# A change to a kernel

A Trainium2 kernel in raw Bass. Each change is traced through the code before it is run; then its result is given, and at the end why.

## The inputs

From the reference program:

~~~python
kernel_name = 'mk_seq_preln_d1_jaxref_r8_ae5e54'
~~~

The reference program's inputs, by name, type and shape:

~~~text
L0_attn_x: float32 [4, 512, 128]
L0_attn_Wd_q_w: float32 [128, 64]
L0_attn_Wd_q_b: float32 [64]
L0_attn_Wu_q_w: float32 [64, 128]
L0_attn_Wu_q_b: float32 [128]
L0_attn_Wq_r_w: float32 [64, 128]
L0_attn_Wq_r_b: float32 [128]
L0_attn_Wk_r_w: float32 [128, 128]
L0_attn_Wk_r_b: float32 [128]
L0_attn_Wd_kv_w: float32 [128, 64]
L0_attn_Wd_kv_b: float32 [64]
L0_attn_Wu_k_w: float32 [64, 128]
L0_attn_Wu_k_b: float32 [128]
L0_attn_Wu_v_w: float32 [64, 128]
L0_attn_Wu_v_b: float32 [128]
L0_attn_Wo_w: float32 [128, 128]
L0_attn_Wo_b: float32 [128]
L0_ffn_Wr: float32 [128, 64]
L0_ffn_br: float32 [64]
L0_ffn_Wup: float32 [64, 128, 32]
L0_ffn_bup: float32 [64, 32]
L0_ffn_Wgate: float32 [64, 128, 32]
L0_ffn_bgate: float32 [64, 32]
L0_ffn_Wdown: float32 [64, 32, 128]
L0_ffn_bdown: float32 [64, 128]
~~~

## The kernel

This version passes the check below. Parts that the changes do not touch are left out, as marked.

~~~python
from contextlib import ExitStack
import concourse.bass as bass
from concourse import mybir
F32 = mybir.dt.float32
BF16 = mybir.dt.bfloat16
I32 = mybir.dt.int32
ALU = mybir.AluOpType
ACT = mybir.ActivationFunctionType
AX = mybir.AxisListType.X
P = 128
B, S, D = 4, 512, 128
NT = S // P
H, HD = 16, 8
LAT = 64
E, HE = 64, 32
GRP, TOPK = 64, 16
TOK = B * S
BUDGET = TOK // GRP * TOPK
HALF = TOK // 2
NB = HALF // GRP
RUN = S // 2
NE = E * HE // P
EPT = P // HE
SCALE = 1.0 / float(H + LAT + LAT) ** 0.5
EPS = 1e-5
QROWS = 48
MROWS = 2
KST = QROWS + MROWS
NPRE, NPOST = 9, 7
NQ = 4
UQ = 2 * NT
NQUAD = B * NQ
ST_LAG = 28
PV_LAG = 5
PT = 8
SORT = [(m, d) for m in (2 ** k for k in range(1, 11)) for d in [0] + [m >> j for j in range(2, 11) if m >> j]]
STAGES_RUN = sum(m <= 256 for m, _ in SORT)
STAGES_PAIR = sum(m <= 512 for m, _ in SORT)
SLOTS = 16 * NQUAD + ST_LAG + 2 * PV_LAG + 2
EARLY = 3 * NE
DIGITS = 8
WD, WKR, WKRS, WR, WO = 0, 128, 256, 384, 448
WUQ, WQR, WQRS = 0, 128, 256
WUK, WUV = 0, 128
CBD, CCQ, CAQ, CBQ, CCK, CAK, CBK, CUP, CGT = 0, 1, 2, 3, 4, 5, 6, 7, 23
KID, KCOS, KSIN = 0, 128, 640
KTRI, KBLK, KH01, KPAIR, KOTHER, KNEXT, KONE = 0, 128, 256, 384, 512, 640, 768
KEND = 896
def pre_base(b):
    return b * NPRE + max(b - 2, 0) * NPOST
def post_base(b):
    return min(b + 3, B) * NPRE + b * NPOST
def pre_slot(b, k):
    return 64 * (b - 1) + 8 + 3 * k if b else k - NPRE
POST_AT = [34, 37, 40, 43, 51, 54, 61]
def post_slot(b, k):
    return 64 * (b + 1) + POST_AT[k]
def nat_use(n):
    return n + max(0, (n + 12) // 16 - 1)
def mt_use(g):
    return min(16 * (g + 1) + 4, 16 * NQUAD) + g
def build(nc, x, wa, wb, cols, rows, wup, wgate, wdown, bdown, trig, cst, selc, kdig, out):
    ctx = ExitStack()
    with ctx:
        def sb(name, shape, dt=F32):
            return ctx.enter_context(nc.sbuf_tensor(name, shape, dt))
        def sem(name):
            return ctx.enter_context(nc.semaphore(name))
        parts_dram = nc.dram_tensor("parts_dram", (B, 2, 2, 3 * 8, 8 * S), BF16, kind="Internal").ap()
        wa_s = sb("wa_s", [P, 576])
        wb_s = sb("wb_s", [P, 384])
        cols_s = sb("cols_s", [P, 39])
        rows_s = sb("rows_s", [P, 320])
        wup_s = sb("wup_s", [P, NE * P])
        wgate_s = sb("wgate_s", [P, NE * P])
        wdown_s = sb("wdown_s", [P, NE, P])
        bdown_s = sb("bdown_s", [E, P])
        cst_s = sb("cst_s", [P, KEND])
        selc_s = sb("selc_s", [P, 8 * P])
        sel_s = sb("sel_s", [96, 8 * P], BF16)
        kdig_s = sb("kdig_s", [P, DIGITS, 16], I32)
        trig_s = sb("trig_s", [P, 1152])
        ident = trig_s[:, KID:KID + P]
# ... lines 84 to 112 left out
        scT = sb("scT", [P, HALF])
        ping = [sb("ping0", [P, HALF]), sb("ping1", [P, HALF])]
        pt_f = pt[:, :, :, :].rearrange("p a b t -> p (a b t)")
        other = pt_f[:, 0:HALF]
        kst_f = kst[:, :, :, :].rearrange("p a h t -> p (a h t)")
        fsp = kst_f[:, 0:3 * HALF].rearrange("p (c t) -> p c t", c=3)
        msf = kst_f[0:E, 3 * HALF:3 * HALF + 2 * TOK].bitcast(F32)
        fs = qst[0:96, :, :, :].rearrange("p a h t -> p (a h t)")[:, 0:2 * TOK].rearrange("p (a t) -> p a t", a=2)
        gsum = sb("gsum", [P, NB])
        gmin = sb("gmin", [P, NB])
# ... lines 123 to 136 left out
        vaug_f = vaug[:, :, :, :, :].rearrange("p a k h c -> p (a k h c)").rearrange("p (n t) -> p n t", t=S)
        act_s, u_s, h_s, yT = vaug_f[:, 0:2], vaug_f[:, 2:4], vaug_f[:, 4:7], vaug_f[:, 7]
        y_s = sb("y_s", [P, 2, NT, P])
        def tiles(flat, first, count):
            return [flat[:, S * k:S * k + S] for k in range(first, first + count)]
# ... lines 142 to 151 left out
        bank = [ctx.enter_context(nc.psum_tensor(f"bank{i}", [P, 512], F32)) for i in range(2)]
        stp = ctx.enter_context(nc.psum_tensor("stp", [P, 2, 2, S], F32))
        obank = ctx.enter_context(nc.psum_tensor("obank", [P, S], F32))
        misc = ctx.enter_context(nc.psum_tensor("misc", [P, 512], F32))
# ... lines 156 to 184 left out
        rmat_out = sem("rmat_out")
        fsp_ready = sem("fsp_ready")
        fs_ready = sem("fs_ready")
        gate_out = sem("gate_out")
        early_done = sem("early_done")
        den_done = sem("den_done")
        up_filled = sem("up_filled")
        gate_filled = sem("gate_filled")
        mask_filled = sem("mask_filled")
        silu_done = sem("silu_done")
        u_done = sem("u_done")
        h_done = sem("h_done")
        down_done = sem("down_done")
        yT_ready = sem("yT_ready")
        yt_filled = sem("yt_filled")
        y_ready = sem("y_ready")
# ... lines 201 to 204 left out
        def h2(q, g1):
            return 4 * (q // 2) + 2 * g1 + q % 2
        @block.sync
        def _(sp):
            sp.dma_start(xin[:, 0], x[0].rearrange("(p i) d -> p i d", i=NT)).then_inc(loaded_x[0], 16)
            for dst, src in ((trig_s[:, KCOS:], trig[:, KCOS:]), (rows_s[:, :], rows[0].partition_broadcast(P))):
                sp.dma_start(dst, src).then_inc(loaded_w, 16)
            for b in range(1, B):
                sp.dma_start(xin[:, b], x[b].rearrange("(p i) d -> p i d", i=NT)).then_inc(loaded_x[b], 16)
            for dst, src in ((wup_s[:, :], wup), (wgate_s[:, :], wgate),
                             (wdown_s[:, :, :], wdown.rearrange("p (n d) -> p n d", n=NE)),
                             (bdown_s[:, :], bdown), (selc_s[0:96, :], selc), (cst_s[:, :], cst),
                             (kdig_s[:, :, :], kdig.rearrange("p (s k) -> p s k", k=16))):
                sp.dma_start(dst, src).then_inc(loaded_ffn, 16)
            def stack(b):
                for a in range(2):
                    sp.wait_ge(parts_ready, 2 * b + a + 1)
                    for hp in range(2):
                        sp.dma_start(parts_dram[b, a, hp].rearrange("(c d) (h t) -> (d h) c t", c=3, h=8),
                                     parts[64 * hp:64 * hp + 64, a]).then_inc(parts_stored[b], 16)
                sp.wait_ge(parts_stored[b], 64)
                if b >= 2:
                    sp.wait_ge(st_filled, 32 * (b - 1))
                for hp in range(2):
                    for r0, reps in ((0, 3), (24, 2), (40, 1)):
                        src = parts_dram[b, 0, hp, 0:8 * reps]
                        r = 64 * hp + r0
                        sp.dma_start(qst[r:r + 8 * reps, b % 2], src.rearrange("r (h t) -> r h t", h=8))\
                          .then_inc(stacks_ready[b % 2], 16)
                    for c in range(6):
                        part = (0, 0, 0, 1, 1, 2)[c]
                        src = parts_dram[b, 1, hp, 8 * part:8 * part + 8]
                        r = 64 * hp + 8 * c
                        sp.dma_start(kst[r:r + 8, b % 2], src.rearrange("r (h t) -> r h t", h=8))\
                          .then_inc(stacks_ready[b % 2], 16)
            def mrows(g):
                b, q = divmod(g, NQ)
                sp.wait_ge(nat_free, mt_use(g) + 1)
                for p in range(MROWS):
                    for hp in range(2):
                        a = h2(q, 0)
                        r, m = 64 * hp + QROWS + p, 4 * p + 2 * hp
                        sp.dma_start(qst[r:r + 1, b % 2, a:a + 3:2, :], mts[m:m + 2, g % 2, :])\
                          .then_inc(mrows_ready[g % 2], 16)
            stack(0)
            for b in range(B):
                for q in range(NQ):
                    if q == 2 and b + 1 < B:
                        stack(b + 1)
                    mrows(NQ * b + q)
            sp.wait_ge(swap_in, 1)
            for k in range(2):
                sp.dma_start(other[64 * k:64 * k + 64, :], ping[0][64 - 64 * k:128 - 64 * k, :]).then_inc(swapped, 16)
            sp.wait_ge(fsp_ready, 3)
            for half in range(2):
                tok = msf.rearrange("e (b h t) -> e b h t", b=B, h=2)[:, :, half]
                sp.dma_start(tok, ping[0][64 * half:64 * half + 64, :].rearrange("e (b t) -> e b t", b=B))\
                  .then_inc(fs_ready, 16)
                for part in range(3):
                    for eg in range(2):
                        r = 64 * half + 32 * eg
                        tok = fs[32 * part:32 * part + 32, eg].rearrange("e (b h t) -> e b h t", b=B, h=2)[:, :, half]
                        sp.dma_start(tok, fsp[r:r + 32, part].rearrange("e (b t) -> e b t", b=B)).then_inc(fs_ready, 16)
            for blk in range(B):
                sp.wait_ge(y_ready, blk + 1)
                sp.dma_start(out[blk].rearrange("(p i) d -> p i d", i=NT), y_s[:, blk % 2])\
                  .then_inc(stored[blk % 2], 16)
            for k in range(2):
                sp.wait_ge(stored[k], 16 * B // 2)
        @block.gpsimd
        def _(pool):
            steps = [0]
            def link(ins):
                steps[0] += 1
                ins.then_inc(pool_step, 1)
                pool.wait_ge(pool_step, steps[0])
            def rsqrt(k):
                pool.wait_ge(var_ready, k + 1)
                pool.tensor_tensor(rstd[:, :], vare[:, :], half_neg[:, :], ALU.pow).then_inc(rstd_ready, 1)
            link(pool.memset(half_neg[:, :], -0.5))
            rsqrt(0)
            pool.memset(vaug[:, :, :, :, :], 0.0).then_inc(pool_step, 1)
            steps[0] += 1
            pool.memset(kst[:, :, :, :], 1.0).then_inc(vzero, 1)
            pool.wait_ge(pool_step, steps[0])
            v = vaug[:, :, :, :, :].rearrange("p a k (f j) c -> p (a k f) j c", j=2)
            for j in range(2):
                pool.memset(v[:, :, j, 16 * j + 8:16 * j + 9], 1.0).then_inc(vzero, 1)
            pool.wait_ge(loaded_w, 96)
            pool.tensor_copy(identb[:, :], ident).then_inc(consts_ready, 1)
            def split(b):
                for a in range(2):
                    pool.wait_ge(misc_free, pre_base(b) + 5 + 3 * a)
                    link(pool.tensor_tensor(rope[:, a, 2], rope[:, a, 2], rope[:, a, 1], ALU.add))
                    if b:
                        pool.wait_ge(parts_stored[b - 1], 64)
                    link(pool.tensor_copy(parts[:, a, 0], rope[:, a, 2]))
                    link(pool.tensor_tensor(rope[:, a, 1], rope[:, a, 2], parts[:, a, 0], ALU.subtract))
                    link(pool.tensor_copy(parts[:, a, 1], rope[:, a, 1]))
                    pool.tensor_tensor(parts[:, a, 2], rope[:, a, 1], parts[:, a, 1], ALU.subtract)\
                        .then_inc(parts_ready, 1)
            def residual(b):
                pool.wait_ge(loaded_x[b], 16)
                if b:
                    pool.wait_ge(misc_free, post_base(b - 1) + 4)
                pool.tensor_tensor(xbo[:, :, :], xin[:, b],
                                   rows_s[:, 128:256].unsqueeze(1).broadcast_to([P, NT, P]), ALU.add)\
                    .then_inc(xbo_ready, 1)
# ... lines 313 to 326 left out
            pool.wait_ge(loaded_ffn, 112)
            pool.tensor_copy(sel_s[:, :], selc_s[0:96, :]).then_inc(consts_ready, 1)
            pool.wait_ge(pv_done, NT * NQUAD)
            pool.wait_ge(parts_stored[B - 1], 64)
            pool.wait_ge(misc_free, post_base(B - 1) + NPOST)
            for t in range(EARLY):
                pool.wait_ge(silu_done, t + 1)
                pool.wait_ge(gate_out, t + 1)
                pool.tensor_tensor(early_u[t], act_s[:, t % 2], u_s[:, t % 2], ALU.mult).then_inc(early_done, 1)
        @block.scalar
        def _(act):
# ... lines 338 to 350 left out
            def post_task(b, k):
# ... lines 352 to 360 left out
                if k == 6:
                    act.wait_ge(misc_filled, base)
                    nc.scalar.activation(scT[:, RUN * b:RUN * b + RUN], misc[:, 0:RUN], ACT.Copy)\
                        .then_inc(misc_free, 1)
            def router_exp(b):
                act.wait_ge(logits_ready, b + 1)
                nc.scalar.activation(sc[:, :, :], sc[:, :, :], ACT.Exp).then_inc(rexp_ready, 1)
            def ffn_out(blk):
                act.wait_ge(down_done, NE * (blk + 1))
                if blk:
                    act.wait_ge(yt_filled, blk)
                nc.scalar.activation(yT, obank[:, :], ACT.Copy).then_inc(yT_ready, 1)
            for dst, src in ((trig_s[:, 0:KCOS], trig[:, 0:KCOS]), (wa_s[:, :], wa), (cols_s[:, :], cols), (wb_s[:, :], wb)):
                act.dma_start(dst, src).then_inc(loaded_w, 16)
# ... lines 375 to 377 left out
            for n in range(SLOTS + 64):
# ... lines 379 to 385 left out
                if (n - ST_LAG) % 2 == 0 and u % UQ == 2 and (u // UQ) % 2 == 0 and 0 < u // UQ <= NQUAD:
# ... lines 387 to 389 left out
                    if g >= NQ:
                        act.wait_ge(misc_filled, post_base(g // NQ - 1) + s + 1)
                    nc.scalar.activation(osb[:, s], obank[:, :], ACT.Copy).then_inc(o_out, 1)
                for b in range(1, B):
                    for k in range(2):
# ... lines 395 to 404 left out
            for t in range(B * NE):
                n = t % NE
                act.wait_ge(up_filled, t + 1)
                if t >= 2:
                    act.wait_ge(early_done, min(t - 1, EARLY))
                if t >= EARLY + 2:
                    act.wait_ge(u_done, t - 1 - EARLY)
                nc.scalar.activation(act_s[:, t % 2], bank[t % 2][:, :], ACT.Silu,
                                     bias=cols_s[:, CUP + n:CUP + n + 1]).then_inc(silu_done, 1)
                if t < EARLY:
                    act.wait_ge(gate_filled, t + 1)
                    nc.scalar.activation(u_s[:, t % 2], stp[:, 0, t % 2], ACT.Identity,
                                         bias=cols_s[:, CGT + n:CGT + n + 1]).then_inc(gate_out, 1)
                if t == EARLY - 1:
                    for blk in range(EARLY // NE - 1):
# ... lines 420 to 424 left out
        def _(pe):
            def tile_w(c):
                return wa_s[:, c:c + P]
# ... lines 428 to 450 left out
            def post_task(b, k):
                pe.wait_ge(misc_free, post_base(b) + k)
                if k in (0, 1):
                    pe.wait_ge(o_out, 2 * b + k + 1)
                    for i in range(NT):
                        last = nc.tensor.transpose(misc[:, P * i:P * i + P], osb[:, k, i::NT], ident)
                elif k == 2:
                    for i in range(NT):
                        last = nc.tensor.transpose(misc[:, P * i:P * i + P], ot[:, i], ident)
                elif k == 3:
                    for i in range(NT):
                        last = nc.tensor.matmul(misc[:, P * i:P * i + P], otT[:, i], tile_w(WO), start=True, stop=True)
                elif k == 4:
                    pe.wait_ge(xn2_ready, b + 1)
                    for i in range(NT):
                        last = nc.tensor.transpose(misc[:, P * i:P * i + P], xn[:, i], ident)
                elif k == 5:
                    for i in range(NT):
                        c = S * b + P * i
                        last = nc.tensor.matmul(misc[:, E * i:E * i + E], x2T[:, c:c + P], wa_s[:, WR:WR + E],
                                                start=True, stop=True)
                else:
                    pe.wait_ge(sc_ready, b + 1)
                    for i in range(NT):
                        r, c = 64 * (i // 2), P * (i % 2)
                        last = nc.tensor.matmul(misc[r:r + 64, c:c + P], sc[:, i], ident, start=True, stop=True)
                last.then_inc(misc_filled, 1)
            def nat(n):
                g, i = divmod(n, 16)
                b, q = divmod(g, NQ)
                t, g1, hp = i // 4, i // 2 % 2, i % 2
                if i == 0 and q == 0:
                    pe.wait_ge(stacks_ready[b % 2], 16 * 18 * (b // 2 + 1))
                use = nat_use(n)
                if use >= 2:
                    pe.wait_ge(nat_free, use - 1)
                r, h = 64 * hp, h2(q, g1)
                nc.tensor.matmul(bank[use % 2][:, :], qst[r:r + QROWS, b % 2, h, P * t:P * t + P],
                                 kst[r:r + QROWS, b % 2, h, :], start=True, stop=True).then_inc(nat_filled, 1)
            def max_rows(g):
                use = mt_use(g)
                pe.wait_ge(nat_free, use - 1)
                pe.wait_ge(mparts_ready, g + 1)
                o = bank[use % 2][0:4 * MROWS, 0:S // 2].bitcast(BF16)
                for t in range(NT):
                    last = nc.tensor.transpose(o[:, P * t:P * t + P],
                                               mpart[:, g % 2, t].rearrange("p a b -> p (a b)"), identb[:, :])
                last.then_inc(nat_filled, 1)
            def scores(u):
                g, k = divmod(u, UQ)
                b, q = divmod(g, NQ)
                kt, g1 = divmod(k, 2)
                if k == 0:
                    pe.wait_ge(mrows_ready[g % 2], 16 * 2 * MROWS * (g // 2 + 1))
# ... lines 505 to 507 left out
                for hp in range(2):
                    r = 64 * hp
                    last = nc.tensor.matmul(stp[:, u % 2, hp], kst[r:r + KST, b % 2, h, P * kt:P * kt + P],
                                            qst[r:r + KST, b % 2, h, :], start=True, stop=True)
                last.then_inc(st_filled, 1)
            def weigh(v):
                g, kt = divmod(v, NT)
                b, q = divmod(g, NQ)
                j = q % 2
                pe.wait_ge(exp_done, 2 * v + 2)
                if kt == 0:
                    pe.wait_ge(misc_free, pre_base(b) + NPRE)
                if kt == 0 and j == 0 and g:
                    pe.wait_ge(o_out, g // 2)
                for hp in range(2):
                    for g1 in range(2):
                        c = 32 * (2 * hp + g1)
                        last = nc.tensor.matmul(obank[c:c + 32, :], vaug[:, b % 2, kt, 8 * hp + h2(q, g1)],
                                                pt[:, (2 * v + g1) % PT, hp], start=(j == 0 and kt == 0),
                                                stop=(j == 1 and kt == NT - 1), tile_position=(0, c))
                last.then_inc(pv_done, 1)
            pe.wait_ge(loaded_w, 96)
# ... lines 530 to 533 left out
            for n in range(SLOTS + 64):
                if n < 16 * NQUAD:
                    nat(n)
                if n >= 16 and n % 16 == 3 and n // 16 <= NQUAD:
                    max_rows(n // 16 - 1)
                if (n - ST_LAG) % 2 == 0 and n >= ST_LAG:
                    u = (n - ST_LAG) // 2
                    if u < UQ * NQUAD:
                        scores(u)
                    if u >= PV_LAG and (u - PV_LAG) % 4 == 0 and u - PV_LAG < UQ * NQUAD:
                        weigh((u - PV_LAG) // 2)
                        weigh((u - PV_LAG) // 2 + 1)
                for b in range(1, B):
                    for k in range(NPRE):
                        if n == pre_slot(b, k):
                            pre_task(b, k)
                for b in range(B):
                    for k in range(NPOST):
                        if n == post_slot(b, k):
                            post_task(b, k)
            pe.wait_ge(loaded_ffn, 112)
            def up_gate(t):
                blk, n = divmod(t, NE)
                xb = x2T[:, S * blk:S * blk + S]
                if t >= 2:
                    pe.wait_ge(silu_done, t - 1)
                nc.tensor.matmul(bank[t % 2][:, :], wup_s[:, P * n:P * n + P], xb, start=True, stop=True)\
                    .then_inc(up_filled, 1)
                if t >= 2:
                    pe.wait_ge(gate_out, min(t - 1, EARLY))
                if t >= EARLY + 2:
                    pe.wait_ge(u_done, t - 1 - EARLY)
                nc.tensor.matmul(stp[:, 0, t % 2], wgate_s[:, P * n:P * n + P], xb, start=True, stop=True)\
                    .then_inc(gate_filled, 1)
            for t in range(EARLY):
                up_gate(t)
            def summed(k, jobs):
                pe.wait_ge(rmat_in, k + 1)
                for c, w, mat, rhs in jobs:
                    last = nc.tensor.matmul(misc[:, c:c + w], cst_s[:, mat:mat + P], rhs, start=True, stop=True)
                last.then_inc(rmat_out, 1)
            for s in range(DIGITS):
                summed(s, [(0, 16, KONE, cnt[:, :])])
            summed(DIGITS, [(0, 1, KONE, one[:, 0:1]), (1, NB, KTRI, eq[:, :]), (17, NB, KBLK, eq[:, :]),
                            (33, 1, KH01, one[:, 1:2])])
            pe.wait_ge(rmat_in, DIGITS + 2)
            nc.tensor.transpose(misc[0:1, 0:P], one[:, 4:5], ident).then_inc(rmat_out, 1)
            pe.wait_ge(rmat_in, DIGITS + 3)
            nc.tensor.transpose(misc[:, P:P + 1], trow[0:1, P:2 * P], ident[0:1, 0:1]).then_inc(rmat_out, 1)
            summed(DIGITS + 3, [(0, 2, KPAIR, one[:, 6:8]), (2, B, KOTHER, eqc[:, :]), (2 + B, B, KNEXT, eqc[:, :])])
            pe.wait_ge(fsp_ready, 3)
            for k in range(B * NT):
                b, i = divmod(k, NT)
                for half in range(2):
                    r = 64 * half
                    last = nc.tensor.matmul(misc[r:r + 64, k:k + 1], ping[0][:, RUN * b + i:RUN * b + RUN:NT],
                                            cst_s[:, KBLK + r:KBLK + r + 1], start=True, stop=True)
            last.then_inc(den_done, 1)
            pe.wait_ge(loaded_ffn, 112)
            pe.wait_ge(consts_ready, 2)
            pe.wait_ge(fs_ready, 16 * 14)
            def down(t):
                blk, n = divmod(t, NE)
                pe.wait_ge(h_done, t + 1)
                if n == 0:
                    if blk:
                        pe.wait_ge(yT_ready, blk)
                    nc.tensor.matmul(obank[:, :], bdown_s[:, :], msf[:, S * blk:S * blk + S], start=True, stop=False)
                nc.tensor.matmul(obank[:, :], wdown_s[:, n], h_s[:, t % 3], start=False, stop=n == NE - 1)\
                    .then_inc(down_done, 1)
            def back(blk):
                pe.wait_ge(yT_ready, blk + 1)
                pe.wait_ge(y_ready, blk + 0) if blk else pe.wait_ge(den_done, 1)
                for i in range(NT):
                    last = nc.tensor.transpose(misc[:, P * i:P * i + P], vaug_f[:, 7, i::NT], ident)
                last.then_inc(yt_filled, 1)
            for t in range(B * NE):
                blk, n = divmod(t, NE)
                if t >= EARLY:
                    up_gate(t)
                if t >= 2:
                    pe.wait_ge(h_done, t - 1)
                nc.tensor.matmul(stp[:, 1, t % 2], sel_s[:, P * (n % 8):P * (n % 8) + P],
                                 fs[:, n // 8, S * blk:S * blk + S], start=True, stop=True).then_inc(mask_filled, 1)
                if t >= 2:
                    down(t - 2)
                if n == 5 and blk:
                    back(blk - 1)
            down(B * NE - 2)
            down(B * NE - 1)
            back(B - 1)
        @block.vector
        def _(dve):
            steps = [0]
            V = nc.vector
            def link(ins):
                steps[0] += 1
                ins.then_inc(dve_step, 1)
                dve.wait_ge(dve_step, steps[0])
            def norm_stats(src):
                for i in range(NT):
                    last = V.bn_stats(stats[:, i], src[:, i])
                link(last)
                for i in range(NT):
                    last = V.bn_aggr(mv[:, i], stats[:, i])
                link(last)
                V.tensor_scalar(vare[:, :], mv[:, :, 1], EPS, None, ALU.add).then_inc(var_ready, 1)
            def norm_apply(src, k):
                dve.wait_ge(rstd_ready, k + 1)
                for i in range(NT):
                    last = V.tensor_scalar(xn[:, i], src[:, i], mv[:, i, 0:1], rstd[:, i:i + 1],
                                           ALU.subtract, ALU.mult)
                return last
            first_norm, second_norm = (0, 1, 2, 4), (3, 5, 6, 7)
            def pre_stats(b):
                dve.wait_ge(loaded_x[b], 16)
                norm_stats(xin[:, b])
            def pre_norm(b):
                norm_apply(xin[:, b], first_norm[b]).then_inc(xn_ready, 1)
            def pre_task(b, k):
                dve.wait_ge(misc_filled, pre_base(b) + k + 1)
                if k in (2, 3, 5, 6):
                    a, c = divmod(k - 2, 3)
                    if b:
                        dve.wait_ge(parts_ready, 2 * (b - 1) + a + 1)
                    col = ((CAQ, CBQ), (CAK, CBK))[a][c]
                    V.scalar_tensor_tensor(out=rope[:, a, c], in0=misc[:, :], scalar=cols_s[:, col:col + 1],
                                           in1=(cosT, sinT)[c], op0=ALU.add, op1=ALU.mult).then_inc(misc_free, 1)
                elif k in (4, 7):
                    a = (k - 4) // 3
# ... lines 664 to 681 left out
            def post_task(b, k):
                if k in (0, 1, 3, 5):
                    dve.wait_ge(misc_filled, post_base(b) + k + 1)
                if k in (0, 1):
                    m = misc[:, :].rearrange("p (r c) -> p r c", c=16)
                    link(V.reciprocal(rden[:, k], m[:, :, 8]))
                    V.tensor_tensor(ot[:, :, 64 * k:64 * k + 64].rearrange("p i (r d) -> p i r d", d=HD),
                                    misc[:, :].rearrange("p (i r c) -> p i r c", i=NT, c=16)[:, :, :, 0:HD],
                                    rden[:, k].rearrange("p (i r) -> p i r", i=NT)
                                    .unsqueeze(3).broadcast_to([P, NT, 8, HD]), ALU.mult).then_inc(misc_free, 1)
                elif k == 3:
                    dve.wait_ge(xbo_ready, b + 1)
# ... lines 694 to 705 left out
            def router_norm(b):
                dve.wait_ge(rexp_ready, b + 1)
                link(V.tensor_reduce(srow[:, 1], sc[:, :, :], AX, ALU.add))
                link(V.reciprocal(srow[:, 2], srow[:, 1]))
                V.tensor_tensor(sc[:, :, :], sc[:, :, :], srow[:, 2].unsqueeze(2).broadcast_to([P, NT, E]),
                                ALU.mult).then_inc(sc_ready, 1)
            def row_max(n):
                g, i = divmod(n, 16)
                t, c = i // 4, 2 * (i % 2) + i // 2 % 2
                use = nat_use(n)
                dve.wait_ge(nat_filled, use + 1)
                V.tensor_reduce(mx[:, g % 2, t, c:c + 1], bank[use % 2][:, :], AX, ALU.max).then_inc(nat_free, 1)
            def max_parts(g):
                dve.wait_ge(nat_free, nat_use(16 * g + 15) + 1)
                if g >= 2:
                    dve.wait_ge(nat_filled, mt_use(g - 2) + 1)
                m = mx[:, g % 2]
                link(V.tensor_scalar(mpart[:, g % 2, :, 0], m, -1.0, None, ALU.mult))
                V.scalar_tensor_tensor(out=mpart[:, g % 2, :, 1], in0=m, scalar=-1.0, in1=mpart[:, g % 2, :, 0],
                                       op0=ALU.mult, op1=ALU.subtract).then_inc(mparts_ready, 1)
            def max_rows(g):
                use = mt_use(g)
                dve.wait_ge(nat_filled, use + 1)
                if g >= 2:
                    dve.wait_ge(mrows_ready[g % 2], 32 * MROWS * (g // 2))
                V.tensor_copy(mts[:, g % 2, :], bank[use % 2][0:4 * MROWS, 0:S // 2].bitcast(BF16))\
                    .then_inc(nat_free, 1)
            def exchange(top_d, low_d, top_s, low_s):
                V.tensor_tensor(top_d, top_s, low_s, ALU.max)
                link(V.tensor_tensor(low_d, top_s, low_s, ALU.min))
# ... lines 736 to 748 left out
            def sort_b(b, ks):
                dve.wait_ge(misc_free, post_base(b) + NPOST)
                for k in ks:
                    sort_stage(k, RUN * b, RUN * b + RUN)
            def merge(b2, ks):
                for k in ks:
                    sort_stage(k, S * (b2 - 1), S * b2)
# ... lines 756 to 760 left out
            for n in range(SLOTS + 64):
                if n < 16 * NQUAD:
                    row_max(n)
                if n % 16 == 15 and n // 16 < NQUAD:
                    max_parts(n // 16)
                if n >= 16 and n % 16 == 3 and n // 16 <= NQUAD:
                    max_rows(n // 16 - 1)
                for b in range(B - 1):
# ... lines 769 to 794 left out
            dve.wait_ge(swapped, 32)
            V.tensor_tensor(ping[1][0:64, :], ping[0][0:64, :], other[0:64, ::-1], ALU.max)
            link(V.tensor_tensor(ping[1][64:128, :], other[64:128, :], ping[0][64:128, ::-1], ALU.min))
            src, side = ping[1], 0
            k = HALF // 2
            while k >= GRP:
                dst = ping[side]
                s_, d_ = (t[:, :].rearrange("p (n a k) -> p n a k", a=2, k=k) for t in (src, dst))
                exchange(d_[:, :, 0], d_[:, :, 1], s_[:, :, 0], s_[:, :, 1])
# ... lines 804 to 811 left out
            def ask():
                asks[0] += 1
                V.engine_nop().then_inc(rmat_in, 1)
                dve.wait_ge(rmat_out, asks[0])
            for s in range(DIGITS):
                link(V.tensor_tensor(cand[:, :], kdig_s[:, s], prefix[:, :].broadcast_to([P, 16]), ALU.bitwise_or))
                link(V.tensor_tensor(ge[:, :, :], gsum[:, :].unsqueeze(1).broadcast_to([P, 16, NB]),
# ... lines 819 to 821 left out
                link(V.scalar_tensor_tensor(out=pick[:, :], in0=misc[:, 0:16], scalar=float(BUDGET),
                                            in1=cand[:, :].bitcast(F32), op0=ALU.is_ge, op1=ALU.mult))
                link(V.tensor_reduce(prefix[:, :].bitcast(F32), pick[:, :], AX, ALU.max))
            least = prefix[:, :].bitcast(F32)
# ... lines 826 to 828 left out
            link(V.tensor_copy(rt[:, 0:34], misc[:, 0:34]))
            V.tensor_scalar(one[:, 2:3], rt[:, 0:1], -1.0, float(BUDGET), ALU.mult, ALU.add)
            link(V.tensor_tensor_scan(gr[:, 0], rt[:, 17:33], rt[:, 17:33], 0.0, ALU.add, ALU.max))
            link(V.scalar_tensor_tensor(out=gr[:, 1], in0=gr[:, 0], scalar=rt[:, 33:34], in1=rt[:, 1:17],
                                        op0=ALU.add, op1=ALU.add))
            link(V.tensor_tensor(gr[:, 2], gr[:, 1], rt[:, 17:33], ALU.subtract))
            link(V.scalar_tensor_tensor(out=gr[:, 3], in0=gr[:, 2], scalar=one[:, 2:3], in1=eq[:, :],
                                        op0=ALU.is_lt, op1=ALU.mult))
            link(V.tensor_tensor(gr[:, 4], gr[:, 3], gt[:, :], ALU.add))
            V.tensor_reduce(one[:, 7:8], gr[:, 4], AX, ALU.add)
            link(V.tensor_scalar(gr[:, 5], gr[:, 4], -3.0, 3.0, ALU.mult, ALU.add))
            link(V.tensor_tensor(gr[:, 0], gr[:, 5], gmin[:, :], ALU.max))
            link(V.tensor_reduce(one[:, 4:5], gr[:, 0], AX, ALU.min))
            ask()
            link(V.tensor_copy(trow[:, 0:P], misc[0:1, 0:P]))
            for k in range(2):
                last = V.tensor_tensor(trow[:, P + E * k:P + E * k + E], trow[:, 0:E], trow[:, E:P], ALU.min)
            link(last)
            ask()
            link(V.tensor_copy(one[:, 5:6], misc[:, P:P + 1]))
            V.tensor_scalar(ping[0][:, :], scT[:, :], one[:, 5:6], None, ALU.is_gt, ALU.add, accum_out=one[:, 6:7])
            link(V.tensor_scalar(ping[1][:, :], scT[:, :], one[:, 5:6], None, ALU.is_equal))
            link(V.tensor_reduce(eqc[:, :], ping[1][:, :].rearrange("p (b t) -> p b t", b=B), AX, ALU.add))
            ask()
            link(V.tensor_copy(rt[:, 0:2 + 2 * B], misc[:, 0:2 + 2 * B]))
            link(V.scalar_tensor_tensor(out=one[:, 9:10], in0=rt[:, 1:2], scalar=float(GRP), in1=rt[:, 0:1],
                                        op0=ALU.mult, op1=ALU.subtract))
            link(V.tensor_tensor_scan(eqo[:, 0], rt[:, 2:2 + B], rt[:, 2:2 + B], 0.0, ALU.add, ALU.max))
            link(V.tensor_tensor(eqo[:, 1], eqo[:, 0], rt[:, 2 + B:2 + 2 * B], ALU.subtract))
            link(V.tensor_tensor_scan(other[:, :], ping[1][:, :], ping[1][:, :], 0.0, ALU.add, ALU.max))
            o_ = other[:, :].rearrange("p (b t) -> p b t", b=B)
            link(V.tensor_tensor(o_, o_, eqo[:, 1].unsqueeze(2).broadcast_to([P, B, RUN]), ALU.add))
            link(V.scalar_tensor_tensor(out=other[:, :], in0=other[:, :], scalar=one[:, 9:10], in1=ping[1][:, :],
                                        op0=ALU.is_le, op1=ALU.mult))
            link(V.tensor_tensor(ping[0][:, :], ping[0][:, :], other[:, :], ALU.add))
            link(V.tensor_tensor(ping[0][:, :], ping[0][:, :], scT[:, :], ALU.mult))
            V.engine_nop().then_inc(fsp_ready, 1)
            link(V.tensor_copy(fsp[:, 0], ping[0][:, :]))
            link(V.tensor_tensor(ping[1][:, :], ping[0][:, :], fsp[:, 0], ALU.subtract))
            link(V.tensor_copy(fsp[:, 1], ping[1][:, :]))
            V.engine_nop().then_inc(fsp_ready, 1)
            V.tensor_tensor(fsp[:, 2], ping[1][:, :], fsp[:, 1], ALU.subtract).then_inc(fsp_ready, 1)
            dve.wait_ge(den_done, 1)
            link(V.tensor_scalar(rtok[:, :], misc[:, 0:NT * B], 1e-6, None, ALU.add))
            link(V.reciprocal(rtok[:, :], rtok[:, :]))
            def finish(blk):
                dve.wait_ge(yt_filled, blk + 1)
                if blk >= 2:
                    dve.wait_ge(stored[blk % 2], 16 * (blk // 2))
                for i in range(NT):
                    k = NT * blk + i
                    last = V.scalar_tensor_tensor(out=y_s[:, blk % 2, i], in0=misc[:, P * i:P * i + P],
                                                  scalar=rtok[:, k:k + 1], in1=x2[:, blk, i],
                                                  op0=ALU.mult, op1=ALU.add)
                last.then_inc(y_ready, 1)
            for t in range(B * NE):
                blk, n = divmod(t, NE)
                if t < EARLY:
                    u = early_u[t]
                    dve.wait_ge(early_done, t + 1)
                else:
                    u = u_s[:, t % 2]
                    dve.wait_ge(gate_filled, t + 1)
                    dve.wait_ge(silu_done, t + 1)
                    if t >= 2:
                        dve.wait_ge(h_done, t - 1)
                    V.scalar_tensor_tensor(out=u, in0=stp[:, 0, t % 2], scalar=cols_s[:, CGT + n:CGT + n + 1],
                                           in1=act_s[:, t % 2], op0=ALU.add, op1=ALU.mult).then_inc(u_done, 1)
                    dve.wait_ge(u_done, t + 1 - EARLY)
                dve.wait_ge(mask_filled, t + 1)
                if t >= 3:
                    dve.wait_ge(down_done, t - 2)
                V.tensor_tensor(h_s[:, t % 3], stp[:, 1, t % 2], u, ALU.mult).then_inc(h_done, 1)
                if n == 6 and blk:
                    finish(blk - 1)
            finish(B - 1)
    return nc
def kernel(**inputs):
    import numpy as np
    import concourse.bacc as bacc
    from concourse.bass_utils import run_bass_kernel_spmd as run
    f = {k: np.asarray(v) for k, v in inputs.items()}
    a = {k[8:]: v for k, v in f.items() if k.startswith("L0_attn_")}
    m = {k[7:]: v for k, v in f.items() if k.startswith("L0_ffn_")}
    order = np.arange(D).reshape(2, 8, HD).transpose(0, 2, 1).reshape(-1)
    swap = order ^ 1
    worder = np.arange(D).reshape(2, 2, 2, 2, HD).transpose(1, 0, 2, 3, 4).reshape(-1)
    wa = np.concatenate([a["Wd_q_w"], a["Wd_kv_w"], a["Wk_r_w"][:, order], a["Wk_r_w"][:, swap],
                         m["Wr"], a["Wo_w"][worder]], axis=1)
    wb = np.concatenate([np.concatenate([a["Wu_q_w"][:, order], a["Wq_r_w"][:, order], a["Wq_r_w"][:, swap]], axis=1),
                         np.concatenate([a["Wu_k_w"][:, order], a["Wu_v_w"], np.zeros((LAT, D), np.float32)], axis=1)])
    cols = np.concatenate([np.concatenate([a["Wd_q_b"], a["Wd_kv_b"]])[:, None],
                           a["Wu_q_b"][order][:, None], a["Wq_r_b"][order][:, None], a["Wq_r_b"][swap][:, None],
                           a["Wu_k_b"][order][:, None], a["Wk_r_b"][order][:, None], a["Wk_r_b"][swap][:, None],
                           m["bup"].reshape(NE, P).T, m["bgate"].reshape(NE, P).T], axis=1)
    rows = np.concatenate([a["Wu_v_b"], a["Wo_b"], m["br"]])[None]
    wup = m["Wup"].transpose(1, 0, 2).reshape(D, E * HE)
    wgate = m["Wgate"].transpose(1, 0, 2).reshape(D, E * HE)
    wdown = m["Wdown"].reshape(NE, P, D).transpose(1, 0, 2).reshape(P, NE * D)
    one = np.float32(1)
    ids = np.arange(D // 2, dtype=np.float32)
    theta = np.power(np.float32(10000.0), np.float32(-2.0) * ids) / np.float32(D // 2)
    angle = np.arange(S, dtype=np.float32)[:, None] * theta[None, :]
    cos, sin = np.cos(angle).T, np.sin(angle).T
    sign = np.where(order % 2 == 0, -one, one)[:, None]
    p = np.arange(P)
    half, ex = p // E, p % E
    same = half[:, None] == half[None, :]
    trig = np.concatenate([np.eye(P, dtype=np.float32), cos[order // 2], sin[order // 2] * sign], axis=1)
    cst = np.concatenate([
        (same & (ex[:, None] < ex[None, :])), same, (half[:, None] < half[None, :]),
        (ex[:, None] == ex[None, :]), (ex[:, None] == ex[None, :]) & ~same,
        (ex[:, None] == ex[None, :]) & (half[:, None] > half[None, :]),
        np.ones((P, P))], axis=1).astype(np.float32)
    selc = np.zeros((3, 32, 8, EPT, HE), np.float32)
# ... lines 944 to 946 left out
    selc = selc.reshape(96, 8 * P)
    kdig = np.array([[k << (4 * (DIGITS - 1 - s)) for k in range(8 if s == 0 else 16)] + [0] * (8 if s == 0 else 0)
                     for s in range(DIGITS)], np.int32)
    kdig = np.broadcast_to(kdig.reshape(1, -1), (P, DIGITS * 16))
    arrays = dict(x=f["L0_attn_x"], wa=wa, wb=wb, cols=cols, rows=rows, wup=wup, wgate=wgate, wdown=wdown,
                  bdown=m["bdown"], trig=trig, cst=cst, selc=selc, kdig=kdig)
    arrays = {k: np.ascontiguousarray(v) for k, v in arrays.items()}
    nc = bacc.Bacc("TRN2", target_bir_lowering=False, num_devices=1)
    args = [nc.dram_tensor(k, v.shape, mybir.dt.from_np(v.dtype), kind="ExternalInput").ap() for k, v in arrays.items()]
    out = nc.dram_tensor("out", (B, S, D), F32, kind="ExternalOutput").ap()
# ... lines 957 to 960 left out
~~~

## The check

Each version is built for the chip and then run in the instruction-level simulator with its race detector on. The run must end, and the outputs must be finite and agree with the reference within bounds. A version can fail by a data race, a semaphore race, a deadlock, NaN or inf, wrong values, a read of memory that it has not written, or a refusal by the build. The simulator fills memory that was never written with NaN and refuses most reads of bytes that still belong to an earlier tile.

## Change 1, to the kernel above

~~~diff
--- before.py
+++ after.py
@@ -38,6 +38,8 @@
 STAGES_PAIR = sum(m <= 512 for m, _ in SORT)
 SLOTS = 16 * NQUAD + ST_LAG + 2 * PV_LAG + 2
 EARLY = 3 * NE
+EARLY_FIRST, EARLY_DIGIT, EARLY_COUNT = 34, 1, 2
+DIRECT = 8
 DIGITS = 8
 WD, WKR, WKRS, WR, WO = 0, 128, 256, 384, 448
 WUQ, WQR, WQRS = 0, 128, 256
@@ -255,12 +257,15 @@
             sp.wait_ge(swap_in, 1)
             for k in range(2):
                 sp.dma_start(other[64 * k:64 * k + 64, :], ping[0][64 - 64 * k:128 - 64 * k, :]).then_inc(swapped, 16)
-            sp.wait_ge(fsp_ready, 3)
+            sp.wait_ge(fsp_ready, 1)
             for half in range(2):
                 tok = msf.rearrange("e (b h t) -> e b h t", b=B, h=2)[:, :, half]
                 sp.dma_start(tok, ping[0][64 * half:64 * half + 64, :].rearrange("e (b t) -> e b t", b=B))\
                   .then_inc(fs_ready, 16)
-                for part in range(3):
+            for part in range(3):
+                if part:
+                    sp.wait_ge(fsp_ready, 1 + part)
+                for half in range(2):
                     for eg in range(2):
                         r = 64 * half + 32 * eg
                         tok = fs[32 * part:32 * part + 32, eg].rearrange("e (b h t) -> e b h t", b=B, h=2)[:, :, half]
@@ -565,7 +570,7 @@
                     pe.wait_ge(u_done, t - 1 - EARLY)
                 nc.tensor.matmul(stp[:, 0, t % 2], wgate_s[:, P * n:P * n + P], xb, start=True, stop=True)\
                     .then_inc(gate_filled, 1)
-            for t in range(EARLY):
+            for t in range(EARLY_FIRST):
                 up_gate(t)
             def summed(k, jobs):
                 pe.wait_ge(rmat_in, k + 1)
@@ -574,13 +579,20 @@
                 last.then_inc(rmat_out, 1)
             for s in range(DIGITS):
                 summed(s, [(0, 16, KONE, cnt[:, :])])
+                for k in range(EARLY_DIGIT):
+                    up_gate(EARLY_FIRST + s * EARLY_DIGIT + k)
+            done = EARLY_FIRST + DIGITS * EARLY_DIGIT
             summed(DIGITS, [(0, 1, KONE, one[:, 0:1]), (1, NB, KTRI, eq[:, :]), (17, NB, KBLK, eq[:, :]),
                             (33, 1, KH01, one[:, 1:2])])
             pe.wait_ge(rmat_in, DIGITS + 2)
             nc.tensor.transpose(misc[0:1, 0:P], one[:, 4:5], ident).then_inc(rmat_out, 1)
             pe.wait_ge(rmat_in, DIGITS + 3)
             nc.tensor.transpose(misc[:, P:P + 1], trow[0:1, P:2 * P], ident[0:1, 0:1]).then_inc(rmat_out, 1)
+            for k in range(EARLY_COUNT):
+                up_gate(done + k)
             summed(DIGITS + 3, [(0, 2, KPAIR, one[:, 6:8]), (2, B, KOTHER, eqc[:, :]), (2 + B, B, KNEXT, eqc[:, :])])
+            for t in range(done + EARLY_COUNT, EARLY):
+                up_gate(t)
             pe.wait_ge(fsp_ready, 3)
             for k in range(B * NT):
                 b, i = divmod(k, NT)
@@ -591,15 +603,32 @@
             last.then_inc(den_done, 1)
             pe.wait_ge(loaded_ffn, 112)
             pe.wait_ge(consts_ready, 2)
-            pe.wait_ge(fs_ready, 16 * 14)
+            pe.wait_ge(gate_out, EARLY)
+            def mask(t):
+                blk, n = divmod(t, NE)
+                if t >= 2:
+                    pe.wait_ge(h_done, t - 1)
+                if t == DIRECT:
+                    pe.wait_ge(fs_ready, 16 * 14)
+                if t < DIRECT:
+                    for half in range(2):
+                        r = 64 * half
+                        for part in range(3):
+                            last = nc.tensor.matmul(stp[:, 1 - half, t % 2, 0:RUN], sel_s[r:r + 32, P * n:P * n + P],
+                                                    fsp[r:r + 32, part, RUN * blk:RUN * blk + RUN],
+                                                    start=part == 0, stop=part == 2)
+                else:
+                    last = nc.tensor.matmul(stp[:, 1, t % 2], sel_s[:, P * (n % 8):P * (n % 8) + P],
+                                            fs[:, n // 8, S * blk:S * blk + S], start=True, stop=True)
+                last.then_inc(mask_filled, 1)
             def down(t):
                 blk, n = divmod(t, NE)
                 pe.wait_ge(h_done, t + 1)
-                if n == 0:
-                    if blk:
-                        pe.wait_ge(yT_ready, blk)
-                    nc.tensor.matmul(obank[:, :], bdown_s[:, :], msf[:, S * blk:S * blk + S], start=True, stop=False)
-                nc.tensor.matmul(obank[:, :], wdown_s[:, n], h_s[:, t % 3], start=False, stop=n == NE - 1)\
+                if n == 0 and blk:
+                    pe.wait_ge(yT_ready, blk)
+                if n == NE - 1:
+                    nc.tensor.matmul(obank[:, :], bdown_s[:, :], msf[:, S * blk:S * blk + S], start=False, stop=False)
+                nc.tensor.matmul(obank[:, :], wdown_s[:, n], h_s[:, t % 3], start=n == 0, stop=n == NE - 1)\
                     .then_inc(down_done, 1)
             def back(blk):
                 pe.wait_ge(yT_ready, blk + 1)
@@ -611,10 +640,7 @@
                 blk, n = divmod(t, NE)
                 if t >= EARLY:
                     up_gate(t)
-                if t >= 2:
-                    pe.wait_ge(h_done, t - 1)
-                nc.tensor.matmul(stp[:, 1, t % 2], sel_s[:, P * (n % 8):P * (n % 8) + P],
-                                 fs[:, n // 8, S * blk:S * blk + S], start=True, stop=True).then_inc(mask_filled, 1)
+                mask(t)
                 if t >= 2:
                     down(t - 2)
                 if n == 5 and blk:
@@ -862,8 +888,8 @@
                                         op0=ALU.is_le, op1=ALU.mult))
             link(V.tensor_tensor(ping[0][:, :], ping[0][:, :], other[:, :], ALU.add))
             link(V.tensor_tensor(ping[0][:, :], ping[0][:, :], scT[:, :], ALU.mult))
+            link(V.tensor_copy(fsp[:, 0], ping[0][:, :]))
             V.engine_nop().then_inc(fsp_ready, 1)
-            link(V.tensor_copy(fsp[:, 0], ping[0][:, :]))
             link(V.tensor_tensor(ping[1][:, :], ping[0][:, :], fsp[:, 0], ALU.subtract))
             link(V.tensor_copy(fsp[:, 1], ping[1][:, :]))
             V.engine_nop().then_inc(fsp_ready, 1)
@@ -898,7 +924,14 @@
                 dve.wait_ge(mask_filled, t + 1)
                 if t >= 3:
                     dve.wait_ge(down_done, t - 2)
-                V.tensor_tensor(h_s[:, t % 3], stp[:, 1, t % 2], u, ALU.mult).then_inc(h_done, 1)
+                if t < DIRECT:
+                    for half in range(2):
+                        c = RUN * half
+                        last = V.tensor_tensor(h_s[:, t % 3, c:c + RUN], stp[:, 1 - half, t % 2, 0:RUN],
+                                               u[:, c:c + RUN], ALU.mult)
+                    last.then_inc(h_done, 1)
+                else:
+                    V.tensor_tensor(h_s[:, t % 3], stp[:, 1, t % 2], u, ALU.mult).then_inc(h_done, 1)
                 if n == 6 and blk:
                     finish(blk - 1)
             finish(B - 1)
~~~

### Trace

1. Hunks in order.
   - Constants: EARLY_FIRST=34, EARLY_DIGIT=1, EARLY_COUNT=2, DIRECT=8.
   - SP: waits `fsp_ready` 1, then 1+part; the loops over part and half swap; buffers msf, fs, fsp, ping[0], semaphore fs_ready.
   - PE: the 48 early `up_gate` calls are spread among the `summed` jobs (banks bank[0..1], stp[:,0,*]).
   - PE: the fs_ready wait moves into `mask(t)`; a `gate_out` wait is added; for t<8 the mask comes from sel_s and fsp into stp[:,1-half,t%2,0:256].
   - PE: the bdown matmul moves to n==15; `start` moves to wdown n==0.
   - PE loop: calls `mask(t)`.
   - DVE: fsp[:,0] is written before the first fsp_ready increment.
   - DVE: for t<8, h_s is made in two halves.

2. Count of early calls. NE = 64*32/128 = 16, EARLY = 48. Calls cover 0..33, then 34..41 (s=0..7), then done=42: 42 and 43, then range(44,48). Each t occurs once and in order, so the cumulative semaphores up_filled and gate_filled keep their meaning.

3. Can the spread calls deadlock? up_gate(34) waits silu_done 33 and gate_out 33. ACT for t=32 waits up_filled 33 and early_done 31; Pool needs silu_done, gate_out, pv_done, parts_stored and misc_free. None of these comes from a digit round. DVE meanwhile waits rmat_out 1, which PE gave before up_gate(34). At the other end, up_gate(47) waits silu_done 46 and gate_out 46, given while ACT handles t=45. ACT's lines 420 to 424 are left out, but they follow gate_out 48 in program order, so `pe.wait_ge(gate_out, EARLY)` is met first. No cycle appears.

4. Do the spread calls disturb the digit sums? `summed` writes misc; up_gate writes bank[t%2] and stp[:,0,t%2]. The banks are disjoint, and DVE reads misc between asks only. The reuse of bank and stp is guarded inside up_gate as before.

5. SP side. DVE now runs `link(V.tensor_copy(fsp[:, 0], ping[0][:, :]))`, then the nop gives 1. The link waits for completion, so value 1 covers both ping[0] and fsp[:,0]. Value 2 follows the linked copy into fsp[:,1]. Value 3 sits on the instruction that writes fsp[:,2]. SP reads part p after 1+p: part 0 after 1, part 1 after 2, part 2 after 3. ping[0] is not written again in printed lines after its final linked multiply.

6. Does the earlier DMA overwrite something DVE still uses? msf occupies kst_f columns 3072 to 7167, fsp columns 0 to 3071; fs lies in qst. DVE between values 1 and 3 touches ping[0], ping[1] and fsp only. The byte ranges are disjoint. The placement of early_u is in the left-out lines; it cannot be checked. Both versions keep the early_u contents until DVE uses them, with the same fs, fsp and msf.

7. fs_ready. Two msf DMAs plus 3*2*2=12 fs DMAs give 14, so 224 is the full sum and needs every DMA complete. `mask(8)` waits for it. The first fs read is that same mask. The first msf read is down(15), called at t=17, so the wait lies ahead of it.

8. Direct mask, t=0. half 0 uses sel_s[0:32], fsp[0:32], columns 0:256, bank stp[:,1,0]. half 1 uses sel_s[64:96], fsp[64:96], bank stp[:,0,0]. sel_s has 96 rows, so 64:96 is inside. Both operands start at partition 64, and both are 32 rows. sel_s is BF16; the bitcast of msf and the copy chain agree with fsp being bf16. Writers: Pool's sel_s copy is covered by consts_ready 2, and fsp by `pe.wait_ge(fsp_ready, 3)`.

9. Are the values right? In fs, row 32*part+e holds part `part` of expert 32*eg+e, taken from fsp row 64*half+32*eg+e. For n<8, eg is 0, so experts 0..31 are at fsp rows r..r+31. The direct form uses selector rows 0:32 (part 0) for all parts in half 0 and rows 64:96 (part 2) in half 1. That is right if the selector blocks are equal per part; the filling lines 944 to 946 are left out, though the sum of three parts through one K=96 matmul needs equal blocks to rebuild the value. Token columns: the half's 256 tokens go to h_s columns 256*half, which matches "(b h t)".

10. Row tiles. The Trainium skill (PSUM) warns that two TensorE writes from different row tiles of one tiling mode into one bank × quadrant collide if nothing orders them. Here rows 0 and rows 64 go to different banks for every t: stp[:,1,t%2] against stp[:,0,t%2]. The next use of a bank is at t+2 with the same row tile. At t=8 the K=96 write enters stp[:,1,0], after h_done 7, which covers t=6. Each group of three starts with start=True in its own bank and is not interleaved within that bank.

11. Are the gate banks free? Gates 46 and 47 are the last early readers of stp[:,0,0] and stp[:,0,1]; `gate_out` 48 covers both ACT reads. For t=2..7, `h_done` t-1 covers the read of t-2. Later up_gate(48) writes stp[:,0,0], whose last direct reader was DVE t=6; PE has waited h_done 46 at mask(47).

12. Does one increment cover both halves? mask_filled sits on the last matmul; the Trainium skill (TensorE) says MATMULs complete in program order, tiles included. On DVE, h_done is on the second multiply; VectorE's queue is strict FIFO, and the next op starts after the pipeline empties, so the first half's write and read are finished too. The two halves write disjoint columns and read different banks, with one PSUM input each. The h_s slot guard `down_done` t-2 still precedes both.

13. obank. down(0) now has start=True with wdown, covering all 512 columns and 128 partitions, so the bits are cleared for the whole bank. n=1..14 accumulate; at n=15, bdown with start=False adds, then wdown stops and increments. For blk 1..3 the wait `yT_ready` blk still precedes the clearing write. ffn_out waits down_done 16*(blk+1), issued after bdown. bdown's K=64 against K=128 neighbours: a K=128 matmul occupies the rows bdown uses, and they complete in order, so they do not run as separate parallel tiles. The interleaved masks are in other banks.

14. u for t<8 is early_u[t], ready by early_done t+1; slices of 256 columns fit. For t=48, u_s[:,0] is written by DVE after early_done 48, so Pool's reads are over.

15. Weighing. No fault was met. The riskiest new access is the half-1 mask write into the gate banks stp[:,0,t%2]; it is closed by `pe.wait_ge(gate_out, EARLY)` at first and by `h_done` afterwards. What remains open is the unseen selector fill and the early_u placement. The forecast is that the version passes.

Verdict before the run: it passes the check (chance of passing: 88 in 100).

### Result

The version passed the check.

## Why change 1 passed

A near version failed with a data race:

~~~text
PsumBankConflict: PSUM bank conflict (core 0): PE WRITE(stp) and the earlier Activation READ(stp) both use PSUM bank 2, partitions 0-31, and nothing orders them: the earlier instruction is Activation instruction #258 and engine PE is only synchronized with Activation instructions through #256.
Prior Instruction I-1240 : ACT Activation wait:S[gate_filled]>=47 out=[dt.float32@vaug_set+1024:[[4096, 128], [1, 512]]] in=[dt.float32@stp_set:[[2048, 128], [1, 512]], dt.float32@cols_s_set+37:[[39, 128], [1, 1]], 1, 0] func=ActivationFunctionType.Identity  update:S[gate_out]++1
[cut]
~~~

From that version to this one:

~~~diff
--- before.py
+++ after.py
@@ -604,4 +604,5 @@
             pe.wait_ge(loaded_ffn, 112)
             pe.wait_ge(consts_ready, 2)
+            pe.wait_ge(gate_out, EARLY)
             def mask(t):
                 blk, n = divmod(t, NE)
~~~

The easiest break is in `mask(t)` at t=0. Its half-1 matmuls write `stp[:, 1 - half, t % 2, 0:RUN]`, which is `stp[:, 0, 0]`, the bank of gate 46. That bank is still read by the scalar engine's Identity into `u_s`.

The last early call, `up_gate(47)`, waits only for `gate_out` 46, which covers t=0 to 45. The added `pe.wait_ge(gate_out, EARLY)` asks for 48, so the reads of gates 46 and 47 are over before `mask(0)` and `mask(1)` write. From t=2 on, `h_done` t-1 guards each reuse.

The near version lacks only that line. Its message names a PE write and the Activation read of `stp_set` at `gate_filled`>=47, which is t=46, in bank 2, with PE synchronised only through #256 while the read is #258. The write's instruction is cut; `mask(0)`, half 1, is the likely one.

Before the change, masks used only `stp[:, 1, ...]`, and the next write to gate 46's bank, `up_gate(48)`, first waited for `gate_out` 47.

The deciding rule is in the Trainium skill's PSUM page, and the message enforces it: two engines on one bank and quadrant must be ordered.

The trace in hindsight. The forecast was right. Step 11 decided it: `gate_out` 48 covers both last gate reads.

Step 12 is false in "the next op starts after the pipeline empties, so the first half's write and read are finished too". The Trainium skill's VectorE page says an op that is not held starts earlier, and that the DRAIN is no data-visibility fence; in-order execution on the one engine is what remains.

The recounted 48 calls, 14 DMAs and t=17 stand. Steps 3, 6 and 9 lean on left-out lines. The pass settles the selector blocks and the `early_u` placement for the simulator only; a chip was not run.

To carry over. When a new matmul borrows PSUM banks that another engine was still draining, compare the last wait value the writing engine has already met with the count that covers the final reads, since a wait lagging by two leaves the last two banks unguarded.
